# A change to a kernel

A Trainium2 kernel in raw Bass. Each change is traced through the code before it is run; then its result is given, and at the end why.

## The inputs

From the reference program:

~~~python
kernel_name = 'mk_prb_d1_jaxref_r4_e2b38f'
~~~

The reference program's inputs, by name, type and shape:

~~~text
L0_attn_hidden_states: float32 [2, 4096, 512]
L0_attn_Wq: float32 [512, 512]
L0_attn_Wk: float32 [512, 512]
L0_attn_Wv: float32 [512, 512]
L0_attn_Wb: float32 [512, 16]
L0_attn_o_norm_weight: float32 [32]
L0_attn_Wo: float32 [512, 512]
L0_ffn_gate_w: float32 [512, 1536]
L0_ffn_up_w: float32 [512, 1536]
L0_ffn_down_w: float32 [1536, 512]
L0_ffn_gate_scale: float32 [1536]
L0_ffn_up_scale: float32 [1536]
L0_ffn_down_scale: float32 [512]
~~~

## The kernel

This version passes the check below. Parts that the changes do not touch are left out, as marked.

~~~python
import concourse.bass as bass
from concourse import mybir
from contextlib import ExitStack
BATCH, LENGTH, DM = 2, 4096, 512
HEADS, DH = 16, 32
INNER = 1536
P = 128
SPAN_B = 256
SPANS = LENGTH // SPAN_B
TOK = BATCH * SPAN_B
TILES = TOK // P
CHUNK = 32
STEPS = SPAN_B // CHUNK
BC = BATCH * STEPS
QUADS = P // DH
MS = HEADS // QUADS
# ... lines 17 to 31 stand in the diff
                       onw: bass.AP, wo: bass.AP, gate_w: bass.AP, up_w: bass.AP, down_w: bass.AP,
                       gate_s: bass.AP, up_s: bass.AP, down_s: bass.AP, out: bass.AP):
    F32, F16, BF16, I32 = mybir.dt.float32, mybir.dt.float16, mybir.dt.bfloat16, mybir.dt.int32
    ALU = mybir.AluOpType
    ACT = mybir.ActivationFunctionType
    AX = mybir.AxisListType.X
# ... lines 38 to 40 left out
    with ctx:
        def sb(name, shape, dt=F32):
            return ctx.enter_context(nc.sbuf_tensor(name, shape, dt))
        def sem(name):
            return ctx.enter_context(nc.semaphore(name))
        w_hi = sb("w_hi", [P, KT_, 3 * DM + P], F16)
        w_lo = sb("w_lo", [P, KT_, 3 * DM + P], F16)
        wo_hi = sb("wo_hi", [P, MS, DM], F16)
        wo_lo = sb("wo_lo", [P, MS, DM], F16)
        wgu = sb("wgu", [P, KT_, 2 * INNER], F16)
        wd = sb("wd", [P, IC, DM], BF16)
        xs = sb("xs", [P, 2, TILES, DM])
        xt_hi = sb("xt_hi", [P, KT_, TOK], F16)
        xt_lo = sb("xt_lo", [P, KT_, TOK], F16)
        f_hi = sb("f_hi", [P, IC, TOK], F16)
        f_lo = sb("f_lo", [P, IC, TOK], F16)
        sg = sb("sg", [P, 2, TOK])
        fuse = sb("fuse", [P, FUSE_RING, TOK])
        kpv = sb("kpv", [P, 3, MS * BC * DH])
        qt = sb("qt", [P, MS * BC, DH])
# ... lines 61 to 74 stand in the diff
        rstd = sb("rstd", [P, TILES])
        ident = sb("ident", [P, P])
        causal = sb("causal", [P, CHUNK])
        ones = sb("ones", [P, 1])
        neg_half = sb("neg_half", [P, MS * BC])
# ... lines 80 to 95 left out
        w_inv = sb("w_inv", [P, 5])
        D = [ctx.enter_context(nc.psum_tensor(f"D{b}", [P, 512], F32)) for b in range(4)]
        T = [ctx.enter_context(nc.psum_tensor(f"T{b}", [P, 512], F32)) for b in range(4)]
        kt, pt, vt = (kpv[:, i, :].rearrange("p (n d) -> p n d", d=DH) for i in range(3))
        a_nat = at[:, :].rearrange("p (g n s) -> p g n s", g=2, n=32)
        t_prob = at[:, :].rearrange("p (g i c) -> p g i c", g=2, i=CHUNK)
# ... lines 102 to 108 stand in the diff
        u_v = vt[:, :, :].rearrange("p (m b c) d -> p b c m d", m=MS, b=BATCH)
        ot_v = qt[:, :, :].rearrange("p (m b c) t -> p b c m t", m=MS, b=BATCH)
        sq_acc = f_hi[:, :, :].rearrange("p a b -> p (a b)").bitcast(F32)
# ... lines 112 to 114 left out
        dense_done, tiled_done = sem("dense_done"), sem("tiled_done")
# ... lines 116 to 121 left out
        amax_ready, amax_summed, scales_ready = sem("amax_ready"), sem("amax_summed"), sem("scales_ready")
        hi_ready, proj_ready = sem("hi_ready"), sem("proj_ready")
        wgu_ready, sq_ready, sq_added = sem("wgu_ready"), sem("sq_ready"), sem("sq_added")
        norms_full, bound2_ready, bound_ready, ffn_ready = (
            sem("norms_full"), sem("bound2_ready"), sem("bound_ready"), sem("ffn_ready"))
        set_v = sem("set_v")
        var_ready, rstd_ready, xn_ready = sem("var_ready"), sem("rstd_ready"), sem("xn_ready")
# ... lines 129 to 142 stand in the diff
            return it * (2 * per_span) + (par * per_span + n)
        block = ctx.enter_context(nc.Block())
        @block.sync
        def _(sp):
# ... lines 147 to 159 left out
            for n in range(12):
# ... lines 161 to 165 left out
                if n < 8:
                    src = (gate_w, up_w)[n % 2][(n // 2) * P:(n // 2 + 1) * P, :]
# ... lines 168 to 197 left out
        def _(pe):
            def quads(out, lhs, rhs, start=True, stop=True):
                for h in range(QUADS):
                    s = slice(32 * h, 32 * h + 32)
                    last = nc.tensor.matmul(out[s], lhs[s], rhs[s], start=start, stop=stop)
                return last
            def transpose_xn(j, bank):
                for k in range(KT_):
                    last = nc.tensor.transpose(D[bank][:, k * P:(k + 1) * P], xn[:, j, k * P:(k + 1) * P], ident[:, :])
                last.then_inc(dense_done, 1)
# ... lines 208 to 215 stand in the diff
            pe.wait_ge(consts, 2)
            for j in range(TILES):
                b = XT_BANKS[j]
# ... lines 219 to 223 left out
            for c in range(2 * IC):
                last = nc.tensor.matmul(T[0][:, c:c + 1], sq_acc[:, c * P:(c + 1) * P], ones[:, :], start=True, stop=True)
# ... lines 226 to 228 left out
            def two_spans(it):
                for par in range(2):
                    def since(per_span, n=0):
                        return at_span(it, par, per_span, n)
                    def take(job):
# ... lines 234 to 257 stand in the diff
                            for w, xp in ((w_hi, xt_hi), (w_hi, xt_lo), (w_lo, xt_hi)):
                                last = nc.tensor.matmul(D[bank][:, :], w[:, k, cols], xp[:, k, :],
# ... lines 260 to 277 stand in the diff
                            pe.wait_ge(qs_ready if g < 2 else o_ready, since(STEPS))
                        else:
                            pe.wait_ge(p_ready, since(8, g - 3))
                        pe.nop(nofuse=True)
                        for n in range(8):
                            both = kq_flat.rearrange("p (n t) -> p n t", t=2 * CHUNK)[:, 8 * g + n, :]
                            last = quads(T[g % 4][:, 64 * n:64 * n + 64], both[:, 0:CHUNK], both)
# ... lines 285 to 292 stand in the diff
                        pe.wait_ge(*((u_ready, since(8, g - 3)) if g >= 4 else (p_ready, since(8, g + 5))))
                        pe.nop(nofuse=True)
                        for n in range(8):
# ... lines 296 to 303 stand in the diff
                                                    start=False, stop=ic == IC - 1)
                        if part == 3:
                            last.then_inc(dense_done, 1)
                    for c in range(STEPS):
# ... lines 308 to 312 left out
                        for b in range(BATCH):
                            for m in range(MS):
                                n, pc = b * MS + m, m * BC + b * STEPS + c
# ... lines 316 to 323 stand in the diff
                        pe.wait_ge(r_ready, since(STEPS, c + 1))
                        if c >= 2:
                            pe.wait_ge(o_ready, since(STEPS, c - 1))
                        pe.nop(nofuse=True)
                        for b in range(BATCH):
                            for m in range(MS):
                                n, pc = b * MS + m, m * BC + b * STEPS + c
                                last = quads(T[2 + c % 2][:, 64 * n:64 * n + 64], vt[:, pc, :],
# ... lines 332 to 348 left out
        def _(act):
# ... lines 350 to 363 left out
            for n in range(8):
# ... lines 365 to 367 left out
                nc.scalar.activation(vt_flat[:, 0:INNER], wgu[:, n // 2, (n % 2) * INNER:(n % 2 + 1) * INNER],
                                     ACT.Square).then_inc(sq_ready, 1)
            act.wait_ge(ffn_ready, 1)
# ... lines 371 to 380 stand in the diff
                        return at_span(it, par, per_span, n)
                    def full(job):
                        act.wait_ge(dense_done, since(DENSE, XT_FIRST + done_dense(job) + 1))
                        return job % 4
                    o_squares(it, par)
# ... lines 386 to 413 stand in the diff
                                             ACT.Copy).then_inc(qs_ready, 1)
                        if c == STEPS - 2:
                            for j in range(TILES):
                                act.wait_ge(dense_done, since(DENSE, XT_FIRST + DONE_XT + j + 1))
# ... lines 418 to 424 left out
        def _(pool):
# ... lines 426 to 444 left out
            for n in range(8):
                acc = sq_acc[:, (n % 2) * INNER:(n % 2 + 1) * INNER]
                pool.wait_ge(sq_ready, n + 1)
                if n:
                    pool.wait_ge(sq_added, n)
                nc.gpsimd.tensor_tensor(acc, acc, vt_flat[:, 0:INNER], ALU.add).then_inc(sq_added, 1)
# ... lines 451 to 459 stand in the diff
                        return at_span(it, par, per_span, n)
                    steps = [0]
                    def step(ins):
                        ins.then_inc(p_step, 1)
# ... lines 464 to 503 stand in the diff
                        pool.nop(nofuse=True)
                        nc.gpsimd.tensor_tensor(xs[:, par, j, :], xs[:, par, j, :], fuse[:, j % 2, :], ALU.add).then_inc(acc_ready, 1)
                    pool.wait_ge(var_ready, since(1, 2))
                    nc.gpsimd.tensor_tensor(rstd[:, :], var_e[:, :], neg_half[:, 0:TILES], ALU.pow).then_inc(rstd_ready, 1)
                    for j in range(TILES):
                        add_down(j)
# ... lines 510 to 516 stand in the diff
                return nc.vector.bn_stats(stats[:, j, :], xs[:, par, j, :])
            def layer_norm_apply(j, par):
                return nc.vector.tensor_scalar(xn[:, j, :], xs[:, par, j, :], mv[:, j, 0:1], rstd[:, j:j + 1],
                                               ALU.subtract, ALU.mult)
            def low_xt(j, bank):
                nc.vector.tensor_tensor(xt_lo[:, :, j * P:(j + 1) * P], D[bank][:, :].rearrange("p (k n) -> p k n", k=KT_),
                                        xt_hi[:, :, j * P:(j + 1) * P], ALU.subtract).then_inc(xt_lo_ready, 1)
            done = [0]
            def one(ins):
                ins.then_inc(set_v, 1)
                done[0] += 1
                dve.wait_ge(set_v, done[0])
# ... lines 529 to 540 left out
            flat = lambda t: t[:, :, :].rearrange("p n d -> p (n d)")
# ... lines 542 to 546 left out
            for n, src in enumerate((flat(qt), flat(kt), flat(vt), wb_raw[:, :, :].rearrange("p k c -> p (k c)"), flat(pt))):
                dve.wait_ge(w_loaded[n], 16)
                nc.vector.tensor_reduce(amax[:, n:n + 1], src, AX, ALU.max, apply_absolute_value=True).then_inc(amax_ready, 1)
            dve.wait_ge(amax_summed, 1)
            one(nc.vector.tensor_scalar(amax_all[:, :], amax_all[:, :], 2.0 ** -100, None, ALU.max))
            one(nc.vector.tensor_scalar(amax_e[:, :].bitcast(I32), amax_all[:, :].bitcast(I32), 0x7F800000, None, ALU.bitwise_and))
# ... lines 553 to 558 stand in the diff
            for k in range(KT_):
                one(nc.vector.tensor_scalar(wb_out(w_hi)[:, k], wb_in[:, k], w_scale[:, 3:4], None, ALU.mult))
            for k in range(KT_):
                ins = nc.vector.scalar_tensor_tensor(wb_out(w_lo)[:, k], wb_in[:, k], w_scale[:, 3:4], wb_out(w_hi)[:, k],
                                                     ALU.mult, ALU.subtract)
            ins.then_inc(proj_ready, 1)
# ... lines 565 to 596 left out
            for n in range(8, 12):
                w, c = round_piece(n)
                one(nc.vector.tensor_tensor(w, w, c, ALU.subtract))
                for i in range(3):
                    ic = 3 * (n - 8) + i
                    ins = nc.vector.tensor_scalar(wd[:, ic, :], w[:, i * DM:(i + 1) * DM], row_inv[:, ic:ic + 1], None, ALU.mult)
                ins.then_inc(wd_ready, 1)
# ... lines 604 to 610 stand in the diff
            per_token = lambda s: s[:, :].unsqueeze(2).to_broadcast([P, MS * BC, DH])
# ... lines 612 to 628 stand in the diff
                        return at_span(it, par, per_span, n)
                    steps = [0]
                    def step(ins):
                        ins.then_inc(v_step, 1)
                        steps[0] += 1
                        return steps[0]
                    def after(n):
                        dve.wait_ge(v_step, since(V_STEPS, n))
                    def full(job):
                        dve.wait_ge(dense_done, since(DENSE, XT_FIRST + done_dense(job) + 1))
                        return job % 4
                    def group(t, m):
                        return flat(t)[:, m * TOK:(m + 1) * TOK]
# ... lines 642 to 692 stand in the diff
                        n0 = 8 * (g % 4)
                        step(nc.vector.tensor_tensor(a_nat[:, g // 4, n0:n0 + 8, :], both[:, :, 0, :],
                                                     beta[:, 8 * g:8 * g + 8].unsqueeze(2).to_broadcast([P, 8, CHUNK]), ALU.mult))
                        nc.vector.tensor_tensor(pt[:, 8 * g:8 * g + 8, :], both[:, :, 1, :],
                                                causal[:, :].unsqueeze(1).to_broadcast([P, 8, CHUNK]), ALU.mult).then_inc(p_ready, 1)
# ... lines 698 to 725 stand in the diff
                    for g in range(8):
# ... lines 727 to 748 stand in the diff
                            dve.wait_ge(flo_ready, since(IC, IC))
                        dve.wait_ge(acc_ready, since(TILES, max(0, j - 1)))
# ... lines 751 to 757 stand in the diff
                            dve.wait_ge(u_ready, since(8, 8))
                        dve.wait_ge(ws_read, since(STEPS, c + 1))
                        u = u_v[:, :, c]
                        nc.vector.tensor_tensor(u, u, blocks(outer_v), ALU.subtract).then_inc(r_ready, 1)
# ... lines 762 to 799 left out
            count = [0]
            def last_step(ins):
                ins.then_inc(v_step, 1)
                count[0] += 1
                return count[0]
            def last_after(n):
                dve.wait_ge(v_step, V_STEPS * SPANS + n)
# ... lines 807 to 813 stand in the diff
                y = xs[:, 1, j, :]
                nc.vector.scalar_tensor_tensor(y, D[j][:, :], w_inv[:, 4:5], y, ALU.mult, ALU.add).then_inc(wo_added, 1)
# ... lines 816 to 833 left out
~~~

## The check

Each version is built for the chip and then run in the instruction-level simulator with its race detector on. The run must end, and the outputs must be finite and agree with the reference within bounds. A version can fail by a data race, a semaphore race, a deadlock, NaN or inf, wrong values, a read of memory that it has not written, or a refusal by the build. The simulator fills memory that was never written with NaN and refuses most reads of bytes that still belong to an earlier tile.

## Change 1, to the kernel above

~~~diff
--- before.py
+++ after.py
@@ -17,15 +17,22 @@
 KT_ = DM // P
 IC = INNER // P
 LN_EPS = O_EPS = 1e-05
-JOB_B, JOB_WO, JOB_GU, JOB_DN = 0, 13, 17, 41
+JOB_K, JOB_V, JOB_B, JOB_Q, JOB_WO, JOB_DN = 0, 4, 8, 9, 21, 41
+PROJECTIONS = 13
 XT_BANKS = [1, 2, 3, 1]
 DENSE, XT_FIRST = 49, 4
 DONE_XT = 44
 TILED = 32
 DONE_UW, DONE_CHAIN = 8, 16
-V_STEPS, P_STEPS = 97, 63
+V_STEPS, P_STEPS = 99, 63
 FUSE_RING = 3
-LOW_AT = {4: 0, 6: 1, 9: 2, 11: 3, 13: 4, 16: 5, 18: 6, 20: 7, 23: 8, 25: 9, 27: 10, 30: 11}
+SPLIT = 10
+LOW_AT = {14: 4, 18: 5, 22: 6, 27: 7}
+OUT_AT = {6: 0, 9: 1, 11: 2, 13: 3}
+FUSE_AT = {17: 4, 21: 5, 25: 6, 29: 7}
+NEWTONS = 3
+def gate_up_job(half):
+    return 13 + half if half < 8 else 17 + half
 def done_dense(job):
     return job if job < JOB_DN + 3 else DENSE - 1
 def delta_block_kernel(nc: bass.Bass, x: bass.AP, wq: bass.AP, wk: bass.AP, wv: bass.AP, wb: bass.AP,
@@ -61,14 +68,15 @@
         kq = sb("kq", [P, MS * BC, 2, CHUNK])
         at = sb("at", [P, 2048])
         mt = sb("mt", [P, 2048])
-        outer_v = sb("outer_v", [P, 256])
+        outer_v = sb("outer_v", [P, 480])
         outer_p = sb("outer_p", [P, 256])
         state = sb("state", [P, BATCH, MS, DH])
         bt = sb("bt", [P, BC, CHUNK])
         tb = sb("tb", [P, MS, BC])
         beta = sb("beta", [P, MS * BC])
         ssk, ssq, sso = (sb(n, [P, MS * BC]) for n in ("ssk", "ssq", "sso"))
-        rk, rq, ro = (sb(n, [P, MS * BC]) for n in ("rk", "rq", "ro"))
+        rk, ro, newton = (sb(n, [P, MS * BC]) for n in ("rk", "ro", "newton"))
+        q_scale = sb("q_scale", [P, 1])
         stats = sb("stats", [P, TILES, 6])
         mv = sb("mv", [P, TILES, 2])
         var_e = sb("var_e", [P, TILES])
@@ -102,7 +110,7 @@
         m_prob = mt[:, :].rearrange("p (g j i) -> p g j i", g=2, j=CHUNK)
         tt = mt[:, :].rearrange("p (n t) -> p n t", t=CHUNK)
         xn = at[:, :].rearrange("p (j d) -> p j d", j=TILES)
-        o_split = mt[:, :].bitcast(F16).rearrange("p (s m n) -> p s m n", s=2, m=MS)
+        o_hi, o_lo = f_hi[:, IC - MS:, :], f_lo[:, IC - MS:, :]
         kq_flat = kq[:, :, :, :].rearrange("p n a t -> p (n a t)")
         o_t = kq_flat[:, 0:2048].rearrange("p (m n) -> p m n", m=MS)
         o_tok = kq_flat[:, 2048:4096]
@@ -129,14 +137,14 @@
         xt_hi_ready, xt_lo_ready = sem("xt_hi_ready"), sem("xt_lo_ready")
         k_raw, q_raw, v_raw, b_raw = sem("k_raw"), sem("q_raw"), sem("v_raw"), sem("b_raw")
         k_sq, q_sq, tb_ready, v_ready = sem("k_sq"), sem("q_sq"), sem("tb_ready"), sem("v_ready")
-        ssk_ready, ssq_ready, rk_pow, rq_pow = sem("ssk_ready"), sem("ssq_ready"), sem("rk_pow"), sem("rq_pow")
-        rk_ready, kn_ready, kq_ready = sem("rk_ready"), sem("kn_ready"), sem("kq_ready")
-        m_ready, t0_ready, tt_ready, p_ready = sem("m_ready"), sem("t0_ready"), sem("tt_ready"), sem("p_ready")
+        ssk_ready, rk_ready, kq_ready = sem("ssk_ready"), sem("rk_ready"), sem("kq_ready")
+        m_ready, zero_ready, diag_ready, t_ready = sem("m_ready"), sem("zero_ready"), sem("diag_ready"), sem("t_ready")
+        tt_ready, p_ready = sem("tt_ready"), sem("p_ready")
         u_ready, w_ready, r_ready, s_ready = sem("u_ready"), sem("w_ready"), sem("r_ready"), sem("s_ready")
         ws_read, qs_ready, otok_ready = sem("ws_read"), sem("qs_ready"), sem("otok_ready")
         sg_ready, f_ready, fhi_ready, flo_ready = sem("sg_ready"), sem("f_ready"), sem("fhi_ready"), sem("flo_ready")
         dn_ready, acc_ready, wo_added = sem("dn_ready"), sem("acc_ready"), sem("wo_added")
-        o_ready, o_sq, sso_ready, ro_pow = sem("o_ready"), sem("o_sq"), sem("sso_ready"), sem("ro_pow")
+        o_ready, o_sq, sso_ready, ro_ready = sem("o_ready"), sem("o_sq"), sem("sso_ready"), sem("ro_ready")
         ot_ready, ohi_ready, olo_ready = sem("ot_ready"), sem("ohi_ready"), sem("olo_ready")
         v_step, p_step = sem("v_step"), sem("p_step")
         def at_span(it, par, per_span, n=0):
@@ -208,8 +216,8 @@
             def project_out(j, bank):
                 n = 0
                 for m in range(MS):
-                    for o_part, w in ((0, wo_hi), (1, wo_hi), (0, wo_lo)):
-                        last = nc.tensor.matmul(D[bank][:, :], o_split[:, o_part, m, j * P:(j + 1) * P], w[:, m, :],
+                    for o_part, w in ((o_hi, wo_hi), (o_lo, wo_hi), (o_hi, wo_lo)):
+                        last = nc.tensor.matmul(D[bank][:, :], o_part[:, m, j * P:(j + 1) * P], w[:, m, :],
                                                 start=n == 0, stop=n == 3 * MS - 1)
                         n += 1
                 last.then_inc(dense_done, 1)
@@ -234,24 +242,24 @@
                         before = job - 4
                         if before < 0:
                             pe.wait_ge(*((dn_ready, since(TILES)) if job == 0 else (xt_lo_ready, since(TILES, TILES))))
-                        elif before < 4:
+                        elif before < JOB_V:
                             pe.wait_ge(k_raw, since(MS, before + 1))
-                        elif before < 8:
-                            pe.wait_ge(q_raw, since(MS, before - 3))
-                        elif before < 9:
+                        elif before < JOB_B:
+                            pe.wait_ge(v_raw, since(MS, before - JOB_V + 1))
+                        elif before < JOB_Q:
                             pe.wait_ge(b_raw, since(1, 1))
-                        elif before < JOB_WO:
-                            pe.wait_ge(v_raw, since(MS, before - 8))
-                        elif before < JOB_GU:
+                        elif before < PROJECTIONS:
+                            pe.wait_ge(q_raw, since(MS, before - JOB_Q + 1))
+                        elif JOB_WO <= before < JOB_WO + TILES:
                             pe.wait_ge(wo_added, since(TILES, before - JOB_WO + 1))
                         else:
-                            ic, up = divmod(before - JOB_GU, 2)
-                            pe.wait_ge(f_ready if up else sg_ready, since(IC, ic + 1))
+                            half = before - (PROJECTIONS if before < JOB_WO else PROJECTIONS + TILES)
+                            pe.wait_ge(f_ready if half % 2 else sg_ready, since(IC, half // 2 + 1))
                         return job % 4
                     pe.wait_ge(xt_lo_ready, since(TILES, TILES))
-                    for job in range(13):
-                        g = (4, 5, 6, 7, 0, 1, 2, 3, 12, 8, 9, 10, 11)[job]
-                        bank = take(JOB_B + job)
+                    for job in range(PROJECTIONS):
+                        g = (4, 5, 6, 7, 8, 9, 10, 11, 12, 0, 1, 2, 3)[job]
+                        bank = take(job)
                         cols = slice(g * P, (g + 1) * P)
                         n = 0
                         for k in range(KT_):
@@ -260,18 +268,15 @@
                                                         start=n == 0, stop=n == 3 * KT_ - 1)
                                 n += 1
                         last.then_inc(dense_done, 1)
-                    pe.wait_ge(olo_ready, since(1, 1))
-                    for j in range(TILES):
-                        project_out(j, take(JOB_WO + j))
-                    def gate_up(ic):
-                        for side in range(2):
-                            bank = take(JOB_GU + 2 * ic + side)
-                            c = side * INNER + ic * P
-                            for k in range(KT_):
-                                nc.tensor.matmul(D[bank][:, :], wgu[:, k, c:c + P], xt_hi[:, k, :], start=k == 0, stop=False)
-                                last = nc.tensor.matmul(D[bank][:, :], wgu[:, k, c:c + P], xt_lo[:, k, :],
-                                                        start=False, stop=k == KT_ - 1)
-                            last.then_inc(dense_done, 1)
+                    def gate_up(half):
+                        bank = take(gate_up_job(half))
+                        ic, side = divmod(half, 2)
+                        c = side * INNER + ic * P
+                        for k in range(KT_):
+                            nc.tensor.matmul(D[bank][:, :], wgu[:, k, c:c + P], xt_hi[:, k, :], start=k == 0, stop=False)
+                            last = nc.tensor.matmul(D[bank][:, :], wgu[:, k, c:c + P], xt_lo[:, k, :],
+                                                    start=False, stop=k == KT_ - 1)
+                        last.then_inc(dense_done, 1)
                     def gram(g):
                         pe.wait_ge(kq_ready, since(MS, g // 2 + 1))
                         if g < 4:
@@ -285,8 +290,12 @@
                         last.then_inc(tiled_done, 1)
                     for g in range(8):
                         gram(g)
-                    for ic in range(IC):
-                        gate_up(ic)
+                        gate_up(g)
+                    pe.wait_ge(olo_ready, since(1, 1))
+                    for j in range(TILES):
+                        project_out(j, take(JOB_WO + j))
+                    for half in range(8, 16):
+                        gate_up(half)
                     pe.wait_ge(v_ready, since(1, 1))
                     for g in range(8):
                         pe.wait_ge(tt_ready, since(2, g // 4 + 1))
@@ -296,8 +305,11 @@
                             pc = 8 * g + n
                             last = quads(T[g % 4][:, 64 * n:64 * n + 64], tt[:, pc, :], kpv[:, 0:3:2, pc * DH:(pc + 1) * DH])
                         last.then_inc(tiled_done, 1)
+                        gate_up(16 + g)
                     def down(j, part):
                         bank = (JOB_DN + j) % 4
+                        if j == 0:
+                            pe.wait_ge(flo_ready, since(IC, 3 * part + 3))
                         for ic in range(3 * part, 3 * part + 3):
                             nc.tensor.matmul(D[bank][:, :], f_hi[:, ic, j * P:(j + 1) * P], wd[:, ic, :], start=ic == 0, stop=False)
                             last = nc.tensor.matmul(D[bank][:, :], f_lo[:, ic, j * P:(j + 1) * P], wd[:, ic, :],
@@ -316,8 +328,6 @@
                                 last = quads(T[c % 2][:, 64 * n:64 * n + 64], state[:, b, m, :],
                                              kq_flat[:, 64 * pc:64 * pc + 64])
                         last.then_inc(tiled_done, 1)
-                        if c == 0:
-                            pe.wait_ge(flo_ready, since(IC, IC))
                         if c % 2 == 0:
                             take(JOB_DN + c // 2)
                         down(c // 2, 2 * (c % 2))
@@ -371,10 +381,10 @@
             flat = lambda t: t[:, :, :].rearrange("p n d -> p (n d)")
             def o_squares(it, par):
                 act.wait_ge(otok_ready, at_span(it, par, 1, 1))
-                nc.scalar.activation(flat(pt), o_tok, ACT.Square).then_inc(o_sq, 1)
+                nc.scalar.activation(flat(pt), o_tok, ACT.Square, scale=q_scale[:, :]).then_inc(o_sq, 1)
             def o_high(it, par):
                 act.wait_ge(ot_ready, at_span(it, par, 1, 1))
-                nc.scalar.activation(o_split[:, 0], o_t, ACT.Copy).then_inc(ohi_ready, 1)
+                nc.scalar.activation(o_hi, o_t, ACT.Copy).then_inc(ohi_ready, 1)
             def two_spans(it):
                 for par in range(2):
                     def since(per_span, n=0):
@@ -386,28 +396,36 @@
                     act.wait_ge(k_raw, since(MS, MS))
                     nc.scalar.activation(at[:, :], flat(kt), ACT.Square, scale=w_inv[:, 1:2]).then_inc(k_sq, 1)
                     o_high(it, par)
-                    act.wait_ge(q_raw, since(MS, MS))
-                    nc.scalar.activation(flat(pt), flat(qt), ACT.Square, scale=w_inv[:, 0:1]).then_inc(q_sq, 1)
+                    act.wait_ge(v_raw, since(MS, MS))
+                    nc.scalar.activation(flat(vt), flat(vt), ACT.Silu, scale=w_inv[:, 2:3]).then_inc(v_ready, 1)
                     act.wait_ge(b_raw, since(1, 1))
                     nc.scalar.activation(tb[:, :, :], bt[:, :, 0:MS].rearrange("p c m -> p m c"), ACT.Tanh,
                                          scale=w_inv[:, 3:4]).then_inc(tb_ready, 1)
-                    act.wait_ge(v_raw, since(MS, MS))
-                    nc.scalar.activation(flat(vt), flat(vt), ACT.Silu, scale=w_inv[:, 2:3]).then_inc(v_ready, 1)
+                    for m in range(MS):
+                        act.wait_ge(q_raw, since(MS, m + 1))
+                        nc.scalar.activation(flat(pt)[:, m * TOK:(m + 1) * TOK], flat(qt)[:, m * TOK:(m + 1) * TOK],
+                                             ACT.Square, scale=w_inv[:, 0:1]).then_inc(q_sq, 1)
                     def high_part(ic):
                         act.wait_ge(f_ready, since(IC, ic + 1))
                         nc.scalar.activation(f_hi[:, ic, :], fuse[:, ic % FUSE_RING, :], ACT.Copy).then_inc(fhi_ready, 1)
-                    for ic in range(IC):
-                        bank = full(JOB_GU + 2 * ic)
+                    def silu_gate(ic):
+                        bank = full(gate_up_job(2 * ic))
                         nc.scalar.activation(sg[:, ic % 2, :], D[bank][:, :], ACT.Silu,
                                              scale=gs[:, ic:ic + 1]).then_inc(sg_ready, 1)
                         if ic:
                             high_part(ic - 1)
-                    high_part(IC - 1)
-                    for g in range(8):
+                    def copy_u(g):
                         act.wait_ge(w_ready, since(8, g + 1))
                         nc.scalar.activation(vt[:, 8 * g:8 * g + 8, :],
                                              T[g % 4][:, :].rearrange("p (n a d) -> p n a d", n=8, a=2)[:, :, 1, :],
                                              ACT.Copy).then_inc(u_ready, 1)
+                    for ic in range(8):
+                        silu_gate(ic)
+                    for g in range(8):
+                        copy_u(g)
+                        if g % 2 == 0:
+                            silu_gate(8 + g // 2)
+                    high_part(IC - 1)
                     for c in range(STEPS):
                         act.wait_ge(ws_read, since(STEPS, c + 1))
                         nc.scalar.activation(ot_v[:, :, c], T[c % 2][:, :].rearrange("p (b m a t) -> p b m a t", b=BATCH, m=MS, a=2)[:, :, :, 1, :],
@@ -451,9 +469,26 @@
             pool.wait_ge(bound2_ready, 1)
             nc.gpsimd.tensor_tensor(b_b[:, :], b_a[:, :], pos_half[:, :], ALU.pow).then_inc(bound_ready, 1)
             pool.wait_ge(ffn_ready, 1)
-            def o_power(it, par):
+            def inverse_root(x, y, step, after_last):
+                for n in range(NEWTONS):
+                    if n:
+                        after_last()
+                    step(nc.gpsimd.tensor_tensor(newton[:, :], y, y, ALU.mult))
+                    after_last()
+                    step(nc.gpsimd.tensor_tensor(newton[:, :], newton[:, :], x, ALU.mult))
+                    after_last()
+                    step(nc.gpsimd.tensor_scalar(newton[:, :], newton[:, :], -0.5, 1.5, ALU.mult, ALU.add))
+                    after_last()
+                    last = nc.gpsimd.tensor_tensor(y, y, newton[:, :], ALU.mult)
+                    if n < NEWTONS - 1:
+                        step(last)
+                return last
+            def o_norm(it, par, step, after_last):
                 pool.wait_ge(sso_ready, at_span(it, par, 1, 1))
-                nc.gpsimd.tensor_tensor(ro[:, :], sso[:, :], neg_half[:, :], ALU.pow).then_inc(ro_pow, 1)
+                inverse_root(sso[:, :], ro[:, :], step, after_last).then_inc(ro_ready, 1)
+            def o_low(it, par):
+                pool.wait_ge(ohi_ready, at_span(it, par, 1, 1))
+                nc.gpsimd.tensor_tensor(o_lo, o_t, o_hi, ALU.subtract).then_inc(olo_ready, 1)
             def two_spans(it):
                 for par in range(2):
                     def since(per_span, n=0):
@@ -464,40 +499,43 @@
                         steps[0] += 1
                     def after_last():
                         pool.wait_ge(p_step, since(P_STEPS, steps[0]))
-                    o_power(it, par)
+                        pool.nop(nofuse=True)
+                    o_norm(it, par, step, after_last)
                     pool.wait_ge(ssk_ready, since(1, 1))
-                    nc.gpsimd.tensor_tensor(rk[:, :], ssk[:, :], neg_half[:, :], ALU.pow).then_inc(rk_pow, 1)
-                    pool.wait_ge(rk_ready, since(1, 1))
-                    nc.gpsimd.tensor_tensor(kt[:, :, :], kt[:, :, :], rk[:, :].unsqueeze(2).to_broadcast([P, MS * BC, DH]),
-                                            ALU.mult).then_inc(kn_ready, 1)
-                    pool.wait_ge(ssq_ready, since(1, 1))
-                    nc.gpsimd.tensor_tensor(rq[:, :], ssq[:, :], neg_half[:, :], ALU.pow).then_inc(rq_pow, 1)
+                    inverse_root(ssk[:, :], rk[:, :], step, after_last).then_inc(rk_ready, 1)
+                    o_low(it, par)
                     def low_part(ic):
                         pool.wait_ge(fhi_ready, since(IC, ic + 1))
                         pool.nop(nofuse=True)
                         nc.gpsimd.tensor_tensor(f_lo[:, ic, :], fuse[:, ic % FUSE_RING, :], f_hi[:, ic, :],
                                                 ALU.subtract).then_inc(flo_ready, 1)
-                    Tm, M = t_prob[:, 0], m_prob[:, 0]
+                    for ic in range(3):
+                        low_part(ic)
                     pool.wait_ge(m_ready, since(2, 1))
                     pool.nop(nofuse=True)
-                    step(nc.gpsimd.memset(at[:, 0:1024], 0.0))
-                    after_last()
+                    nc.gpsimd.memset(at[:, 0:1024], 0.0).then_inc(zero_ready, 1)
+                    low_part(3)
+                    pool.wait_ge(diag_ready, since(1, 1))
                     pool.nop(nofuse=True)
-                    step(nc.gpsimd.memset(at[:, 0:1024:CHUNK + 1], 1.0))
-                    for j in range(CHUNK - 1):
-                        rows, cols = CHUNK - 1 - j, j + 1
-                        tmp = outer_p[:, 0:rows * cols].rearrange("p (i c) -> p i c", c=cols)
+                    for j in range(SPLIT, CHUNK - 1):
+                        rows, cols = CHUNK - 1 - j, j + 1 - SPLIT
+                        shape = [P, 2, rows, cols]
+                        tmp = outer_p[:, 0:2 * rows * cols].rearrange("p (g i c) -> p g i c", g=2, c=cols)
+                        if j > SPLIT:
+                            after_last()
+                        step(nc.gpsimd.tensor_tensor(tmp, m_prob[:, :, j, j + 1:].unsqueeze(3).to_broadcast(shape),
+                                                     t_prob[:, :, j, SPLIT:j + 1].unsqueeze(2).to_broadcast(shape), ALU.mult))
                         after_last()
-                        step(nc.gpsimd.tensor_tensor(tmp, M[:, j, j + 1:].unsqueeze(2).to_broadcast([P, rows, cols]),
-                                                     Tm[:, j, 0:cols].unsqueeze(1).to_broadcast([P, rows, cols]), ALU.mult))
-                        after_last()
-                        ins = nc.gpsimd.tensor_tensor(Tm[:, j + 1:, 0:cols], Tm[:, j + 1:, 0:cols], tmp, ALU.subtract)
+                        rest = t_prob[:, :, j + 1:, SPLIT:j + 1]
+                        ins = nc.gpsimd.tensor_tensor(rest, rest, tmp, ALU.subtract)
                         if j < CHUNK - 2:
                             step(ins)
                         else:
-                            ins.then_inc(t0_ready, 1)
+                            ins.then_inc(t_ready, 1)
                         if j in LOW_AT:
                             low_part(LOW_AT[j])
+                    for ic in range(8, IC):
+                        low_part(ic)
                     assert steps[0] == P_STEPS, steps
                     def add_down(j):
                         pool.wait_ge(dn_ready, since(TILES, j + 1))
@@ -510,7 +548,14 @@
             two_spans(0)
             with pool.Fori(1, SPANS // 2) as it:
                 two_spans(it)
-            o_power(SPANS // 2, 0)
+            count = [0]
+            def last_step(ins):
+                ins.then_inc(p_step, 1)
+                count[0] += 1
+            def after_last():
+                pool.wait_ge(p_step, P_STEPS * SPANS + count[0])
+            o_norm(SPANS // 2, 0, last_step, after_last)
+            o_low(SPANS // 2, 0)
         @block.vector
         def _(dve):
             def layer_norm_stats(j, par):
@@ -553,6 +598,7 @@
             one(nc.vector.tensor_scalar(w_scale[:, :].bitcast(I32), amax_e[:, :].bitcast(I32), -1.0, float((254 + 13) << 23),
                                         ALU.mult, ALU.add))
             one(nc.vector.tensor_scalar(w_inv[:, :].bitcast(I32), amax_e[:, :].bitcast(I32), float(13 << 23), None, ALU.subtract))
+            one(nc.vector.tensor_scalar(q_scale[:, :], w_inv[:, 0:1], float(DH) ** -0.5, None, ALU.mult))
             nc.vector.tensor_scalar(w_inv[:, 3:4], w_inv[:, 3:4], 0.5, None, ALU.mult).then_inc(scales_ready, 1)
             wb_out = lambda w: w[:, :, 3 * DM:].rearrange("p k (h q) -> p k h q", q=32)[:, :, :, 0:MS]
             wb_in = wb_raw[:, :, :].rearrange("p k (m h) -> p k h m", h=QUADS)
@@ -604,7 +650,7 @@
                 dve.wait_ge(wd_ready, n - 7)
             one(nc.vector.memset(state[:, :, :, :], 0.0))
             one(nc.vector.memset(qt[:, :, :], 0.0))
-            one(nc.vector.memset(mt[:, :], 0.0))
+            one(nc.vector.memset(ssq[:, :], 1.0))
             dve.wait_ge(consts, 3 + QUADS)
             nc.vector.memset(xs[:, 1], 0.0).then_inc(ffn_ready, 1)
             dve.wait_ge(ffn_ready, 1)
@@ -612,17 +658,17 @@
             def o_by_token(it, par):
                 dve.wait_ge(o_ready, at_span(it, par, STEPS))
                 nc.vector.transpose(o_tok, flat(qt)).then_inc(otok_ready, 1)
+            def root_guess(x, y):
+                return nc.vector.tensor_scalar(y.bitcast(I32), x.bitcast(I32), -0.5, float(0x5F3759DF), ALU.mult, ALU.add)
             def o_sums(it, par, after, step):
                 dve.wait_ge(o_sq, at_span(it, par, 1, 1))
                 after(step(nc.vector.tensor_reduce(sso[:, :], pt[:, :, :], AX, ALU.add)))
-                nc.vector.tensor_scalar(sso[:, :], sso[:, :], 1.0 / DH, O_EPS, ALU.mult, ALU.add).then_inc(sso_ready, 1)
+                after(step(nc.vector.scalar_tensor_tensor(sso[:, :], sso[:, :], 1.0 / DH, ssq[:, :], ALU.mult, ALU.add)))
+                root_guess(sso[:, :], ro[:, :]).then_inc(sso_ready, 1)
             def o_scale(it, par, step):
-                dve.wait_ge(ro_pow, at_span(it, par, 1, 1))
+                dve.wait_ge(ro_ready, at_span(it, par, 1, 1))
                 o3 = o_tok.rearrange("p (n d) -> p n d", d=DH)
-                return step(nc.vector.tensor_tensor(o3, o3, per_token(ro), ALU.mult))
-            def o_low(it, par):
-                dve.wait_ge(ohi_ready, at_span(it, par, 1, 1))
-                nc.vector.tensor_tensor(o_split[:, 1], o_t, o_split[:, 0], ALU.subtract).then_inc(olo_ready, 1)
+                return step(nc.vector.scalar_tensor_tensor(o3, o3, q_scale[:, :], per_token(ro), ALU.mult, ALU.mult))
             def two_spans(it):
                 for par in range(2):
                     def since(per_span, n=0):
@@ -642,51 +688,55 @@
                     def to_tokens(job, dst, ready):
                         bank = full(job)
                         nc.vector.transpose(dst, D[bank][:, :]).then_inc(ready, 1)
+                    def to_width(m, side):
+                        src = (kt, qt)[side]
+                        ins = nc.vector.transpose(kq[:, m * BC:(m + 1) * BC, side, :], group(src, m).rearrange("p (n d) -> p n d", d=DH))
+                        if side:
+                            ins.then_inc(kq_ready, 1)
+                    def q_sum(m):
+                        dve.wait_ge(q_sq, since(MS, m + 1))
+                        step(nc.vector.tensor_reduce(ssq[:, m * BC:(m + 1) * BC], pt[:, m * BC:(m + 1) * BC, :], AX, ALU.add))
                     o_by_token(it, par)
-                    to_tokens(JOB_B + 0, group(kt, 0), k_raw)
-                    to_tokens(JOB_B + 1, group(kt, 1), k_raw)
+                    to_tokens(JOB_K + 0, group(kt, 0), k_raw)
+                    to_tokens(JOB_K + 1, group(kt, 1), k_raw)
                     o_sums(it, par, after, step)
-                    to_tokens(JOB_B + 2, group(kt, 2), k_raw)
+                    to_tokens(JOB_K + 2, group(kt, 2), k_raw)
+                    to_tokens(JOB_K + 3, group(kt, 3), k_raw)
                     n = o_scale(it, par, step)
-                    to_tokens(JOB_B + 3, group(kt, 3), k_raw)
+                    dve.wait_ge(k_sq, since(1, 1))
+                    k_sum = step(nc.vector.tensor_reduce(ssk[:, :], at[:, :].rearrange("p (n d) -> p n d", d=DH), AX, ALU.add))
+                    after(k_sum)
+                    k_sum = step(nc.vector.tensor_scalar(ssk[:, :], ssk[:, :], 1e-24, None, ALU.max))
+                    after(k_sum)
+                    root_guess(ssk[:, :], rk[:, :]).then_inc(ssk_ready, 1)
+                    to_tokens(JOB_V + 0, group(vt, 0), v_raw)
+                    nc.vector.transpose(kq_flat[:, 0:2048], o_tok).then_inc(ot_ready, 1)
+                    for m in range(1, MS):
+                        to_tokens(JOB_V + m, group(vt, m), v_raw)
+                    dve.wait_ge(rk_ready, since(1, 1))
+                    n = step(nc.vector.scalar_tensor_tensor(kt[:, :, :], kt[:, :, :], w_inv[:, 1:2], per_token(rk), ALU.mult, ALU.mult))
+                    to_tokens(JOB_B, bt[:, :, :].rearrange("p c q -> p (c q)"), b_raw)
                     after(n)
-                    nc.vector.transpose(kq_flat[:, 0:2048], o_tok).then_inc(ot_ready, 1)
-                    to_tokens(JOB_B + 4, group(qt, 0), q_raw)
-                    dve.wait_ge(k_sq, since(1, 1))
-                    n = step(nc.vector.tensor_reduce(ssk[:, :], at[:, :].rearrange("p (n d) -> p n d", d=DH), AX, ALU.add))
-                    after(n)
-                    nc.vector.tensor_scalar(ssk[:, :], ssk[:, :], 1e-24, None, ALU.max).then_inc(ssk_ready, 1)
-                    to_tokens(JOB_B + 5, group(qt, 1), q_raw)
-                    dve.wait_ge(rk_pow, since(1, 1))
-                    nc.vector.tensor_scalar(rk[:, :], rk[:, :], w_inv[:, 1:2], None, ALU.mult).then_inc(rk_ready, 1)
-                    o_low(it, par)
-                    to_tokens(JOB_B + 6, group(qt, 2), q_raw)
-                    to_tokens(JOB_B + 7, group(qt, 3), q_raw)
-                    to_tokens(JOB_B + 8, bt[:, :, :].rearrange("p c q -> p (c q)"), b_raw)
-                    dve.wait_ge(q_sq, since(1, 1))
-                    n = step(nc.vector.tensor_reduce(ssq[:, :], pt[:, :, :], AX, ALU.add))
-                    after(n)
-                    nc.vector.tensor_scalar(ssq[:, :], ssq[:, :], 1e-24, None, ALU.max).then_inc(ssq_ready, 1)
-                    to_tokens(JOB_B + 9, group(vt, 0), v_raw)
+                    dve.wait_ge(olo_ready, since(1, 1))
+                    for m in range(MS):
+                        to_width(m, 0)
                     dve.wait_ge(tb_ready, since(1, 1))
                     step(nc.vector.tensor_scalar(beta[:, :], tb[:, :, :].rearrange("p m c -> p (m c)"), 0.5, 0.5, ALU.mult, ALU.add))
-                    dve.wait_ge(rq_pow, since(1, 1))
-                    n = step(nc.vector.tensor_scalar(rq[:, :], rq[:, :], w_inv[:, 0:1], float(DH) ** -0.5, ALU.mult, ALU.mult))
-                    after(n)
-                    q_done = step(nc.vector.tensor_tensor(qt[:, :, :], qt[:, :, :], per_token(rq), ALU.mult))
-                    for m in range(1, MS):
-                        to_tokens(JOB_B + 9 + m, group(vt, m), v_raw)
+                    for m in range(MS):
+                        to_tokens(JOB_Q + m, group(qt, m), q_raw)
+                        dve.wait_ge(q_raw, since(MS, m + 1))
+                        to_width(m, 1)
+                        if m:
+                            q_sum(m - 1)
+                    q_sum(MS - 1)
+                    after(steps[0])
+                    step(nc.vector.tensor_scalar(ssq[:, :], ssq[:, :], 1e-24, O_EPS, ALU.max, ALU.mult))
                     def fuse_tile(ic):
-                        bank = full(JOB_GU + 2 * ic + 1)
+                        bank = full(gate_up_job(2 * ic + 1))
                         dve.wait_ge(sg_ready, since(IC, ic + 1))
                         dve.wait_ge(flo_ready, since(IC, max(0, ic + 1 - FUSE_RING)))
                         nc.vector.scalar_tensor_tensor(fuse[:, ic % FUSE_RING, :], D[bank][:, :], usf[:, ic:ic + 1], sg[:, ic % 2, :],
                                                        ALU.mult, ALU.mult).then_inc(f_ready, 1)
-                    def to_width(m):
-                        for side, src in ((0, kt), (1, qt)):
-                            ins = nc.vector.transpose(kq[:, m * BC:(m + 1) * BC, side, :], group(src, m).rearrange("p (n d) -> p n d", d=DH))
-                            if side:
-                                ins.then_inc(kq_ready, 1)
                     def read_gram(g):
                         dve.wait_ge(tiled_done, since(TILED, g + 1))
                         both = T[g % 4][:, :].rearrange("p (n a t) -> p n a t", n=8, a=2)
@@ -698,28 +748,19 @@
                     def by_problem(s):
                         after(steps[0])
                         nc.vector.transpose(m_prob[:, s], a_nat[:, s].rearrange("p n j -> p j n")).then_inc(m_ready, 1)
-                    def solve_steps(j0, j1):
-                        Tm, M = t_prob[:, 1], m_prob[:, 1]
-                        for j in range(j0, j1):
-                            rows, cols = CHUNK - 1 - j, j + 1
-                            tmp = outer_v[:, 0:rows * cols].rearrange("p (i c) -> p i c", c=cols)
-                            after(steps[0])
-                            n = step(nc.vector.tensor_tensor(tmp, M[:, j, j + 1:].unsqueeze(2).to_broadcast([P, rows, cols]),
-                                                             Tm[:, j, 0:cols].unsqueeze(1).to_broadcast([P, rows, cols]), ALU.mult))
-                            after(n)
-                            step(nc.vector.tensor_tensor(Tm[:, j + 1:, 0:cols], Tm[:, j + 1:, 0:cols], tmp, ALU.subtract))
+                    def solve_step(j):
+                        rows, cols = CHUNK - 1 - j, min(j + 1, SPLIT)
+                        shape = [P, 2, rows, cols]
+                        tmp = outer_v[:, 0:2 * rows * cols].rearrange("p (g i c) -> p g i c", g=2, c=cols)
+                        after(steps[0])
+                        n = step(nc.vector.tensor_tensor(tmp, m_prob[:, :, j, j + 1:].unsqueeze(3).to_broadcast(shape),
+                                                         t_prob[:, :, j, 0:cols].unsqueeze(2).to_broadcast(shape), ALU.mult))
+                        after(n)
+                        rest = t_prob[:, :, j + 1:, 0:cols]
+                        step(nc.vector.tensor_tensor(rest, rest, tmp, ALU.subtract))
                     def t_transposed(s):
-                        n = step(nc.vector.transpose(tt[:, 32 * s:32 * s + 32, :].rearrange("p n t -> p t n"), t_prob[:, s]))
-                        after(n)
-                        nc.vector.tensor_tensor(tt[:, 32 * s:32 * s + 32, :], tt[:, 32 * s:32 * s + 32, :],
-                                                beta[:, 32 * s:32 * s + 32].unsqueeze(2).to_broadcast([P, 32, CHUNK]),
-                                                ALU.mult).then_inc(tt_ready, 1)
-                    dve.wait_ge(kn_ready, since(1, 1))
-                    after(q_done)
-                    for m in range(MS):
-                        to_width(m)
-                    dve.wait_ge(acc_ready, since(TILES, 0))
-                    for j in range(TILES):
+                        nc.vector.transpose(tt[:, 32 * s:32 * s + 32, :].rearrange("p n t -> p t n"), t_prob[:, s]).then_inc(tt_ready, 1)
+                    def add_out(j):
                         bank = full(JOB_WO + j)
                         y = xs[:, 1 - par, j, :]
                         nc.vector.scalar_tensor_tensor(y, D[bank][:, :], w_inv[:, 4:5], y, ALU.mult, ALU.add).then_inc(wo_added, 1)
@@ -727,22 +768,36 @@
                         read_gram(g)
                         if g == 4:
                             by_problem(0)
+                        if g in (2, 4, 6):
+                            fuse_tile(g // 2 - 1)
                     by_problem(1)
                     dve.wait_ge(m_ready, since(2, 2))
                     n = step(nc.vector.memset(at[:, 1024:2048], 0.0))
                     after(n)
-                    step(nc.vector.memset(at[:, 1024:2048:CHUNK + 1], 1.0))
-                    for ic in range(IC):
-                        fuse_tile(ic)
-                        solve_steps(3 * ic, min(3 * ic + 3, CHUNK - 1))
-                    dve.wait_ge(t0_ready, since(1, 1))
+                    dve.wait_ge(zero_ready, since(1, 1))
+                    for s in range(2):
+                        ins = nc.vector.transpose(at[:, 1024 * s:1024 * (s + 1):CHUNK + 1], beta[:, 32 * s:32 * s + 32])
+                    ins.then_inc(diag_ready, 1)
+                    fuse_tile(3)
+                    dve.wait_ge(acc_ready, since(TILES, 0))
+                    dve.wait_ge(diag_ready, since(1, 1))
+                    for j in range(CHUNK - 1):
+                        solve_step(j)
+                        if j in OUT_AT:
+                            add_out(OUT_AT[j])
+                        if j in FUSE_AT:
+                            fuse_tile(FUSE_AT[j])
+                    after(steps[0])
+                    dve.wait_ge(t_ready, since(1, 1))
                     t_transposed(0)
-                    after(steps[0])
                     t_transposed(1)
                     for g in range(8):
                         dve.wait_ge(tiled_done, since(TILED, DONE_UW + g + 1))
                         nc.vector.transpose(kq[:, 8 * g:8 * g + 8, 0, :],
                                             T[g % 4][:, :].rearrange("p (n a d) -> p n a d", n=8, a=2)[:, :, 0, :]).then_inc(w_ready, 1)
+                        if g in (2, 4, 6):
+                            fuse_tile(7 + g // 2)
+                    fuse_tile(IC - 1)
                     def read_down(j):
                         bank = full(JOB_DN + j)
                         if j == 0:
@@ -751,7 +806,7 @@
                         nc.vector.tensor_tensor(fuse[:, j % 2, :], D[bank][:, :], ds_row[:, :], ALU.mult).then_inc(dn_ready, 1)
                     for c in range(STEPS):
                         halves = lambda bank: bank[:, :].rearrange("p (b m a t) -> p b m a t", b=BATCH, m=MS, a=2)
-                        blocks = lambda tmp: tmp[:, :].rearrange("p (b m t) -> p b m t", b=BATCH, m=MS)
+                        blocks = lambda tmp: tmp[:, 0:256].rearrange("p (b m t) -> p b m t", b=BATCH, m=MS)
                         dve.wait_ge(tiled_done, since(TILED, DONE_CHAIN + 2 * c + 1))
                         nc.vector.transpose(blocks(outer_v), halves(T[c % 2])[:, :, :, 0, :]).then_inc(ws_read, 1)
                         if c == 0:
@@ -807,7 +862,6 @@
             o_sums(SPANS // 2, 0, last_after, last_step)
             last_after(o_scale(SPANS // 2, 0, last_step))
             nc.vector.transpose(kq_flat[:, 0:2048], o_tok).then_inc(ot_ready, 1)
-            o_low(SPANS // 2, 0)
             dve.wait_ge(acc_ready, TILES * SPANS)
             for j in range(TILES):
                 dve.wait_ge(dense_done, XT_FIRST + SPANS * DENSE + j + 1)
~~~

### Trace

1. Hunks in diff order.
 - Job constants and `gate_up_job`: halves 0-7 become jobs 13-20, WO 21-24, halves 8-23 jobs 25-40, DN 41-44. `V_STEPS` becomes 99; `LOW_AT`, `OUT_AT`, `FUSE_AT`, `SPLIT` are set.
 - Buffers: `outer_v` 256 to 480 columns, `newton` and `q_scale` new, `rq` gone; `o_hi`/`o_lo` move from `mt` to `f_hi`/`f_lo` rows 8-11.
 - Semaphores: `rq_pow`, `kn_ready`, `t0_ready` and others replaced by `zero_ready`, `diag_ready`, `t_ready`, `ro_ready`.
 - PE: K, V, B, Q order; `gate_up(half)` interleaved with gram, WO and the U/W matmuls; the `flo_ready` wait moves into `down`.
 - ACT: V before Q squares, Q squares per group, `silu_gate`/`copy_u` interleaved.
 - Pool: Newton roots, `o_low`, both problem halves for columns from 10 up, new low-part places.
 - DVE: root guesses, later q sums, diagonal from beta, columns 0-9 of both halves, fuse tiles and WO adds placed by `j`.

2. Do the step constants agree? Pool: each `inverse_root` steps 3*3+2 = 11, two give 22. The solve covers j=10..30, 21 trips at 2 with the last at 1, giving 41. The sum 63 equals `P_STEPS`. DVE: 2 (`o_sums`), 1 (`o_scale`), 2 (k), 1 (kt), 1 (beta), 4 (`q_sum`), 1 (ssq), 8 (gram), 1 (memset), 62 (solve) = 83. The old printed part was 81 of 97, so 16 stand in the chain; 83+16 = 99. Both counts close.

3. Do the temporaries fit? DVE needs 2*(31-j)*min(j+1,10): j=0 60, j=9 440, j=30 20; the maximum 440 is below 480. Pool needs 2*(31-j)*(j-9): j=10 42, j=20 242, j=30 42; 242 is below 256. Columns of a triangular solve are independent, so DVE on columns 0-9 and Pool on 10-30 write disjoint elements of `at`, and both only read `mt`.

4. Is the new diagonal right? `at[:, 1024*s:1024*(s+1):CHUNK + 1]` has elements 0,33,...,1023, that is 32. The transpose of beta's 32x32 blocks gives problem by token, the layout of `t_prob`. It seeds each column with beta, replacing the later multiplication of `tt`. `after(n)` covers DVE's zeroes and the beta step, and `zero_ready` covers Pool's zeroes.

5. Is the changed o normalisation equal? `q_scale = w_inv0 * DH**-.5`. The output is s*o/sqrt(mean((s*o)^2) + eps*ssq), which equals the old form with rq multiplied through. `ssq` holds max(ssq,1e-24)*eps from the previous span, and 1.0 from the memset before the first. Three Newton steps from the bit guess are enough for fp32-like accuracy. The integer constant passes through fp32 and moves by at most tens of units, harmless in a guess.

6. Does Pool overwrite `newton` while the `o_norm` tail reads it? The tail increments `ro_ready`; DVE waits for that in `o_scale`, and only later posts `ssk_ready`, for which Pool waits before the second root. The Trainium skill's GPSIMD Engine Reference says that consecutive Pool instructions are no barrier between its cores, but this chain through DVE orders the two.

7. Does moving `o_hi`/`o_lo` into `f_hi`/`f_lo` rows 8-11 collide? `high_part(8)` needs `f_ready` 9 from `fuse_tile(8)`, which DVE issues after `add_out(3)` has waited for job 24, the last WO read. `low_part(8)` follows `fhi_ready` 9. The new `o_t` read by Pool ends in `olo_ready`, for which DVE waits before `to_width(m, 0)` overwrites `kq`. No overlap remains there.

8. Can PE progress through jobs 13-28? Job 21 has before=17, half 4, `sg_ready` 3. Job 24 has half 7, `f_ready` 4, met by `fuse_tile(3)`, issued before the solve. Job 25 (half 8) needs `wo_added` 1, met at j=6. Job 28 needs `wo_added` 4, met at j=13. Job 30 has half 9, `f_ready` 5, met at j=17. PE progresses.

9. Early Pool low parts: `low_part(2)` needs `fhi_ready` 3. `high_part(2)` runs in `silu_gate(3)`, after gate half 6; its `f_ready` 3 comes from `fuse_tile(2)` at g=6. Then Pool zeroes `at` and posts `zero_ready`. `low_part(3)` needs `high_part(3)` in `silu_gate(4)`, which needs job 25, hence `wo_added` 1 at DVE's j=6. DVE starts the solve after its own `diag_ready`, with no further wait on Pool. No cycle here.

10. Middle low parts: is `high_part` always ahead? The ACT body is `if ic: high_part(ic - 1)` inside `silu_gate(ic)`. The first loop is `for ic in range(8): silu_gate(ic)`, so `high_part` runs for 0..6. That is 7 increments of `fhi_ready`. Pool at j=14, 18, 22 calls `low_part(4)`, (5), (6), needing 5, 6, 7: all met.

11. At j=27 Pool calls `low_part(7)`: `pool.wait_ge(fhi_ready, since(IC, ic + 1))`, in the first span a wait for 8. Who supplies the eighth? `high_part(7)` is only called by `silu_gate(8)`. ACT's second loop is `copy_u(g)` followed by `if g % 2 == 0: silu_gate(8 + g // 2)`, so `copy_u(0)` comes first, with `act.wait_ge(w_ready, since(8, g + 1))`, a wait for 1. `o_high` increments `ohi_ready`, not this semaphore.

12. Who supplies `w_ready` 1? DVE does, in the U/W loop, after `dve.wait_ge(t_ready, since(1, 1))`. Pool posts `t_ready` by `ins.then_inc(t_ready, 1)` only at j=30. The circle is Pool j=27 on `fhi_ready` 8, ACT on `w_ready` 1, DVE on `t_ready` 1, Pool j=30. These ACT, Pool and DVE lines are printed, and engine programs do not overtake a wait. `fuse_tile(7)` at j=29 completes on DVE, but that supplies only `f_ready` 8; ACT cannot reach its wait for it.

13. Could another place release it? PE's first U/W group waits for `tt_ready`, which also follows `t_ready`. No earlier span exists to leave a surplus, as `since` is cumulative. The circle closes in span 0 on every schedule.

14. Remaining: `down` with j=0 waits for `flo_ready` 3, 6, 9, 12, and Pool would post 8-11 without needing the chain. `q_sum` waits match the per-group `q_sq` increments. The final `o_norm` uses 63*16 plus its count. None fails before the circle.

15. Ranking: the circle of steps 11-12 is certain and lies in the first span; no race or bad value was found ahead of it. The forecast is a deadlock with Pool stopped at j=27.

Verdict before the run: it deadlocks (chance of passing: 3 in 100).

### Result

The version deadlocked.

~~~text
DeadlockException: Deadlock detected!
simulate(): machine quiescent with 22 timeline(s) still parked — deadlock:
  core 0 I-101: parked on SemWait { wait: SyncWait { sync_type: semaphore, id: 162, ant_name: Some("wo_added"), wait_mode: sem_ge_reg, wait_value: None, wait_reg: Some("SP_tmp_98") }, receive_overhead_ns: 0 }
  core 0 I-7249: parked on SemWait { wait: SyncWait { sync_type: semaphore, id: 150, ant_name: Some("w_ready"), wait_mode: sem_ge_imm, wait_value: Some(1), wait_reg: None }, receive_overhead_ns: 8 }
  core 0 I-8065: parked on SemWait { wait: SyncWait { sync_type: semaphore, id: 158, ant_name: Some("fhi_ready"), wait_mode: sem_ge_imm, wait_value: Some(8), wait_reg: None }, receive_overhead_ns: 8 }
[cut]
~~~

## Trying a fix

Steps 11 and 12 found it: I-8065 on `fhi_ready` 8 is Pool's `low_part(7)`, I-7249 on `w_ready` 1 is ACT's `copy_u(0)`. The message is cut after the third parked wait. `high_part(7)` must precede the `copy_u` loop and run only once.

~~~diff
--- before.py
+++ after.py
@@ -413,5 +413,5 @@
                         nc.scalar.activation(sg[:, ic % 2, :], D[bank][:, :], ACT.Silu,
                                              scale=gs[:, ic:ic + 1]).then_inc(sg_ready, 1)
-                        if ic:
+                        if ic not in (0, 8):
                             high_part(ic - 1)
                     def copy_u(g):
@@ -422,4 +422,5 @@
                     for ic in range(8):
                         silu_gate(ic)
+                    high_part(7)
                     for g in range(8):
                         copy_u(g)
~~~

`high_part(7)` now waits only for `f_ready` 8, which DVE posts at j=29 without `t_ready`; its `flo_ready` 5 comes from Pool's j=14. Pool then passes j=27, and each span still counts 12 `fhi_ready` increments. `silu_gate(9)` still follows the wait that frees its `sg` half. The later U/W waits close when followed, but races or values across spans, partly in left-out lines, were hidden so far. Chance of passing: 77 in 100.

The patched version passed the check.

The run confirms the order in simulation; nothing was run on a chip. Moving `high_part(7)` cures the circle and gives up only its place behind the gate's activation in `silu_gate(8)`. It costs `copy_u(0)` no later wait on DVE, since `fuse_tile(7)` already precedes the first `w_ready`. Running `low_part(7)` after Pool's solve, with the other late low parts, would break the circle too (not run), so the "must" written before the run was too strict. Neither hunk was run alone.

## Why change 1 failed

A stream stopped at a wait cannot reach its own later increment. Before the change, ACT issued every gate and every high part, `high_part(IC - 1)` included, ahead of its first wait for `w_ready`, so no high part waited behind `w_ready`, which follows the whole solve. The later high parts did follow earlier solve steps on DVE, through `fuse_tile`, but none needed Pool's `t0_ready`.

The same unsatisfiable waits stand in the programs, so a chip would hang too (not run); the Trainium skill's "Debugging Trainium Hangs" lists such dependencies as a cause.

The trace in hindsight. The forecast of a deadlock was right, by the real cause. Steps 10 to 12 decided it, and step 13 excluded a surplus.

Step 3 is false in "j=0 60": 2*31*1 is 62. Step 9's "with no further wait on Pool" is too wide: `fuse_tile(3)`, before the solve, and `fuse_tile(4)` to `fuse_tile(7)`, inside the solve, wait for `flo_ready` 1 to 5, and Pool meets those waits. Neither point alters the result.

Step 2 took the chain's 16 steps from left-out lines by subtraction. The patched version carries the rest of the change, so no other fault in it fails this check.

To carry over. When a loop that issues increments is split around waits on another engine, count the increments issued before the split (a call one trip late, such as `high_part(ic - 1)`, leaves one fewer) against the consumer's waits that must be met before the other engine can answer.
